# A change to a kernel

A Trainium2 kernel in raw Bass. Each change is traced through the code before it is run; then its result is given, and at the end why.

## The inputs

From the reference program:

~~~python
kernel_name = 'mk_gnn_preln_d2_gnn_r8_8ed162'
~~~

The reference program's inputs, by name, type and shape:

~~~text
x: float32 [12500, 32]
src: int32 [412500]
dst: int32 [412500]
edge_attr_4: float32 [412500, 4]
edge_attr_8: float32 [412500, 8]
L0_gnn_W: float32 [64, 32]
L0_gnn_b: float32 [32]
L1_gnn_W1: float32 [8, 64]
L1_gnn_b1: float32 [64]
L1_gnn_W2: float32 [64, 64]
L1_gnn_b2: float32 [64]
L1_gnn_W3: float32 [64, 256]
L1_gnn_b3: float32 [256]
L1_gnn_Ws: float32 [8, 8]
L1_gnn_Wv: float32 [8, 8]
~~~

## The kernel

This version passes the check below.

~~~python
import concourse.bass as bass
from concourse import mybir
from contextlib import ExitStack
N = 12500
E = 412500
F = 32
MUL = 8
HR = 64
NB = 8
NTP = 4 * MUL * MUL
EPS = 1e-5
P = 128
C = 12
CHUNK = P * C
S = -(-E // CHUNK)
TWICE = S * CHUNK - E
MASKED = TWICE // C
assert TWICE % C == 0 and S % 2 == 1
PAIRS = C // 2
W = 56
NWIN = -(-N // W)
NPAD = N + W
GRP = 4
NG = C // GRP
B = MUL * MUL
TW = 7 * B
NP = 125
NJ = N // NP
QB = P // F
NQ = NJ // QB
JB = 15
JC = 16
K_ID, K_IOTA, K_COMB, K_THR = 0, P, P + W, P + W + 2 * F
K_ALL = K_THR + NWIN
def constants():
    import numpy as np
    k = np.zeros((P, K_ALL), np.float32)
    k[:, K_ID:K_ID + P] = np.eye(P)
    k[:, K_IOTA:K_IOTA + W] = np.arange(W)
    scale = 1.0 / np.sqrt(2.0 * MUL) / np.sqrt(16.0)
    for w in range(MUL):
        for i in range(3):
            col = K_COMB + F + MUL + w * 3 + i
            if i > 0:
                k[(i - 1) * MUL + w, col] = scale
            k[(3 + i) * MUL + w, col] = scale
        for u in range(MUL):
            k[w * MUL + u, K_COMB + w] = scale
            k[B + w * MUL + u, K_COMB + w] = scale / np.sqrt(3.0)
            k[B + w * MUL + u, K_COMB + F + MUL + w * 3] = scale
    k[:, K_THR:] = np.arange(1, NWIN + 1) * W
    return k
def walk(eng, passes, step, at_start, at_end=None):
    even, odd = (S + 1) // 2, S // 2
    with eng.Fori(0, passes) as r:
        at_start(r)
        step(r=r, n=r * S, s=0, slot=0, use=r * even, then=r * odd)
        with eng.Fori(0, (S - 3) // 2) as i:
            step(r=r, n=r * S + i * 2 + 1, s=i * 2 + 1, slot=1, use=r * odd + i, then=r * even + i + 1)
            step(r=r, n=r * S + i * 2 + 2, s=i * 2 + 2, slot=0, use=r * even + i + 1, then=r * odd + i + 1)
        step(r=r, n=r * S + (S - 2), s=S - 2, slot=1, use=r * odd + (odd - 1), then=r * even + (even - 1))
        step(r=r, n=r * S + (S - 1), s=S - 1, slot=0, use=r * even + (even - 1), then=None)
        if at_end is not None:
            at_end(r)
def is_first(s):
    return isinstance(s, int) and s == 0
def is_last(s):
    return isinstance(s, int) and s == S - 1
def edges_of(s, a):
    if isinstance(s, int):
        rows = a[min(s * CHUNK, E - CHUNK):min(s * CHUNK, E - CHUNK) + CHUNK]
    else:
        rows = a[bass.ds(s * CHUNK, CHUNK)]
    if len(rows.shape) == 1:
        return rows.rearrange("(p c) -> p c", c=C)
    return rows.rearrange("(p c) k -> p (c k)", c=C)
def gnn(nc, x, src, dst, ea4, ea8, w0, b0, w1, b1, w2, b2, w3, b3, ws, wv, consts, out):
    f32, i32 = mybir.dt.float32, mybir.dt.int32
    ALU, ACT, AX = mybir.AluOpType, mybir.ActivationFunctionType, mybir.AxisListType
    with ExitStack() as ctx:
        ctx.enter_context(nc.allow_non_contiguous_dma(reason="the small weights and tables, once"))
        def sb(name, shape, dt=f32):
            return ctx.enter_context(nc.sbuf_tensor(name, shape, dt))
        def sem(name):
            return ctx.enter_context(nc.semaphore(name))
        x_sb = sb("x_sb", [P, NJ, F])
        h_sb = sb("h_sb", [P, NJ, F])
        lin_sb = sb("lin_sb", [P, NJ, F])
        work = sb("work", [P, NG * GRP * TW])
        stat = sb("stat", [P, 3, NJ])
        rcount = sb("rcount", [P, NJ])
        hT = sb("hT", [P, 2, NP])
        agg_t = sb("agg_t", [P, NPAD])
        agg_m = sb("agg_m", [P, NPAD])
        dst_all = agg_t[:, 0:3 * CHUNK].bitcast(i32).rearrange("p (q e) -> p q e", q=3)
        low = sb("low", [P, 3])
        span = sb("span", [P, 3])
        base0 = sb("base0", [P, S])
        base = sb("base", [P, S])
        base_at = sb("base_at", [1, S], i32)
        span_row = sb("span_row", [1, 3 * P])
        over = sb("over", [1, NWIN])
        widest = sb("widest", [1, 2])
        npass = sb("npass", [1, 1], i32)
        src_sb = sb("src_sb", [P, 2, C], i32)
        dst_sb = sb("dst_sb", [P, 2, C], i32)
        sh_sb = sb("sh_sb", [P, 2, C, 4])
        rad_sb = sb("rad_sb", [P, 2, C * NB])
        local = sb("local", [P, C])
        onehot = sb("onehot", [P, 2, C, W])
        rows = sb("rows", [P, 2, C, 2 * F])
        shared = sb("shared", [P, 2 * C * 2 * 3 * MUL + C * 3 * MUL])
        act1 = shared[:, 0:PAIRS * P].rearrange("p (a q e) -> p a q e", a=2, q=3)
        radT = shared[0:C * NB, PAIRS * P:PAIRS * P + P]
        n_coef = 2 * C * 3 * MUL
        coef = shared[:, 0:n_coef].rearrange("p (a c g u) -> p a c g u", a=2, c=C, g=3)
        coef_v = shared[:, n_coef:2 * n_coef].rearrange("p (a c i u) -> p a c i u", a=2, c=C, i=3)
        dots = shared[:, 2 * n_coef:].rearrange("p (c u i) -> p c u i", c=C, i=3)
        hidden = sb("hidden", [P, 2, C * P])
        act2 = hidden[:, :, 0:PAIRS * P]
        act2_1 = hidden[0:HR + 1]
        prod = work[:].rearrange("p (a t k) -> p a t k", a=NG, t=GRP)
        k_sb = sb("k_sb", [P, K_ALL])
        ident = k_sb[:, K_ID:K_ID + P]
        w_self0 = sb("w_self0", [P, P])
        w_self1 = sb("w_self1", [P, P])
        w_mean = sb("w_mean", [P, F + 1])
        bias0 = sb("bias0", [P, F])
        w1_sb = sb("w1_sb", [C * NB, PAIRS, P])
        w2_sb = sb("w2_sb", [P, P])
        lin_flat = lin_sb[:].rearrange("p j f -> p (j f)")
        w3_raw = lin_flat[0:HR + 1, 0:NTP]
        w3_sb = sb("w3_sb", [HR + 1, NTP])
        b1_sb = sb("b1_sb", [P, 1])
        b2_sb = sb("b2_sb", [P, 1])
        ps = ctx.enter_context(nc.psum_tensor("ps", [P, 8, 512], f32))
        PS_IN, PS_H = 6, 7
        PS_M, PS_T = 6, 7
        h_dram = [nc.dram_tensor(f"h{k}_dram", [N, F], f32, kind="Internal").ap() for k in range(2)]
        act2_dram = nc.dram_tensor("act2_dram", [S, HR, PAIRS, 2, P], f32, kind="Internal").ap()
        low_dram = nc.dram_tensor("low_dram", [3 * P], f32, kind="Internal").ap()
        span_dram = nc.dram_tensor("span_dram", [3 * P], f32, kind="Internal").ap()
        zeroed, zeroed2 = sem("zeroed"), sem("zeroed2")
        x_in, k_in, weights_in, dst_in = sem("x_in"), sem("k_in"), sem("weights_in"), sem("dst_in")
        prep, ones = sem("prep"), sem("ones")
        spans, spans_out, spans_in = sem("spans"), sem("spans_out"), sem("spans_in")
        tables = sem("tables")
        norm, squared, rooted = sem("norm"), sem("squared"), sem("rooted")
        h_ready, h_out = sem("h_ready"), sem("h_out")
        turned, hT_ready, self_ready, self_used = sem("turned"), sem("hT_ready"), sem("self_ready"), sem("self_used")
        summed, node_step, out_ready, out_sent = sem("summed"), sem("node_step"), sem("out_ready"), sem("out_sent")
        pool_go = sem("pool_go")
        class Layer:
            def __init__(self, k):
                self.start = sem(f"start{k}")
                self.src_in = [sem(f"src_in{k}{a}") for a in range(2)]
                self.dst_in = [sem(f"dst_in{k}{a}") for a in range(2)]
                self.rad_in = [sem(f"rad_in{k}{a}") for a in range(2)]
                self.rows_in = [sem(f"rows_in{k}{a}") for a in range(2)]
                self.based = sem(f"based{k}")
                self.masked = sem(f"masked{k}")
                self.onehot = sem(f"onehot{k}")
                self.scattered = sem(f"scattered{k}")
                self.added = sem(f"added{k}")
                self.tick = sem(f"tick{k}")
                self.shifted = sem(f"shifted{k}")
        L0, L1 = Layer(0), Layer(1)
        turned_in, radT_done = sem("turned_in"), sem("radT_done")
        hid1, act1_done, hid2, act2_done = sem("hid1"), sem("act1_done"), sem("hid2"), sem("act2_done")
        scaled, dotted, coef_done = sem("scaled"), sem("dotted"), sem("coef_done")
        act2_out = [sem(f"act2_out{a}") for a in range(2)]
        act2_in = [sem(f"act2_in{a}") for a in range(2)]
        tpw, prod_a, prod_b, reduced, feats = sem("tpw"), sem("prod_a"), sem("prod_b"), sem("reduced"), sem("feats")
        block = ctx.enter_context(nc.Block())
        NW = QB * 5 + 2 + C + 2 * 3 + 2
        def hidden_of(s):
            at = act2_dram[s:s + 1] if isinstance(s, int) else act2_dram[bass.ds(s, 1)]
            return at.rearrange("a h q b e -> h (a q) b e")
        @block.sync
        def _(sp):
            sp.dma_start(x_sb[0:NP], x.rearrange("(p j) f -> p j f", j=NJ)).then_inc(x_in, 16)
            sp.dma_start(k_sb[:], consts).then_inc(k_in, 16)
            sp.wait_ge(zeroed2, 1)
            full = 2 * P
            sp.dma_start(dst_all[:, 0:2], dst[0:full * CHUNK].rearrange("(q p e) -> p q e", q=2, e=CHUNK)).then_inc(dst_in, 16)
            sp.dma_start(dst_all[0:S - 1 - full, 2], dst[full * CHUNK:(S - 1) * CHUNK].rearrange("(p e) -> p e", e=CHUNK)).then_inc(dst_in, 16)
            sp.dma_start(dst_all[S - 1 - full:S - full, 2], dst[E - CHUNK:E].rearrange("(p e) -> p e", e=CHUNK)).then_inc(dst_in, 16)
            sp.wait_ge(zeroed, 1)
            for q in range(QB):
                sp.dma_start(w_self0[q * F:q * F + F, q * F:q * F + F], w0[0:F]).then_inc(weights_in, 16)
                sp.dma_start(w_self1[q * F:q * F + MUL, q * F:q * F + MUL], ws).then_inc(weights_in, 16)
                for i in range(3):
                    at = q * F + MUL + i
                    sp.dma_start(w_self1[at:at + 3 * MUL - 2:3, at:at + 3 * MUL - 2:3], wv).then_inc(weights_in, 16)
            sp.dma_start(w_mean[64:64 + F, 0:F], w0[F:2 * F]).then_inc(weights_in, 16)
            sp.dma_start(bias0[:], b0.unsqueeze(0).broadcast_to([P, F])).then_inc(weights_in, 16)
            for c in range(C):
                sp.dma_start(w1_sb[c * NB:c * NB + NB, c // 2, (c % 2) * HR:(c % 2) * HR + HR], w1).then_inc(weights_in, 16)
            for a in range(2):
                half = slice(a * HR, a * HR + HR)
                sp.dma_start(w2_sb[half, half], w2).then_inc(weights_in, 16)
                sp.dma_start(b1_sb[half], b1.unsqueeze(1)).then_inc(weights_in, 16)
                sp.dma_start(b2_sb[half], b2.unsqueeze(1)).then_inc(weights_in, 16)
            sp.dma_start(w3_raw[0:HR], w3).then_inc(weights_in, 16)
            sp.dma_start(w3_raw[HR:HR + 1], b3.unsqueeze(0)).then_inc(weights_in, 16)
            sp.wait_ge(spans, 3)
            sp.dma_start(low_dram.rearrange("(q p) -> p q", q=3), low[:]).then_inc(spans_out, 16)
            sp.dma_start(span_dram.rearrange("(q p) -> p q", q=3), span[:]).then_inc(spans_out, 16)
            sp.wait_ge(spans_out, 32)
            sp.dma_start(base0[:], low_dram[0:S].unsqueeze(0).broadcast_to([P, S])).then_inc(spans_in, 16)
            sp.dma_start(span_row[:], span_dram.unsqueeze(0)).then_inc(spans_in, 16)
            sp.wait_ge(h_ready, 1)
            sp.dma_start(h_dram[0].rearrange("(p j) f -> p j f", j=NJ), h_sb[0:NP]).then_inc(h_out, 16)
            sp.wait_ge(tables, 1)
            passes = sp.value_load(npass[0:1, 0:1], min_val=1, max_val=NWIN)
            def load0(r, n, s, slot, use, then):
                sp.wait_ge(L0.added, n + 1)
                sp.dma_start(src_sb[:, slot], edges_of(s, src)).then_inc(L0.src_in[slot], 16)
                sp.dma_start(dst_sb[:, slot], edges_of(s, dst)).then_inc(L0.dst_in[slot], 16)
                sp.dma_start(rad_sb[:, slot], edges_of(s, ea8)).then_inc(L0.rad_in[slot], 16)
            walk(sp, passes, load0, lambda r: sp.wait_ge(L0.start, r + 1))
            sp.wait_ge(h_ready, 2)
            sp.dma_start(h_dram[1].rearrange("(p j) f -> p j f", j=NJ), h_sb[0:NP]).then_inc(h_out, 16)
            sp.wait_ge(act2_out[0], passes * (32 * ((S + 1) // 2)) + 32)
            sp.sem_inc(L1.tick)
            sp.wait_ge(act2_out[1], passes * (32 * (S // 2)) + 32)
            sp.sem_inc(L1.tick)
            def load1(r, n, s, slot, use, then):
                sp.wait_ge(scaled, n + 1)
                sp.dma_start(src_sb[:, slot], edges_of(s, src)).then_inc(L1.src_in[slot], 16)
                sp.wait_ge(tpw, n * NG + NG)
                sp.dma_start(act2_1[0:HR, slot], hidden_of(s).rearrange("h q b e -> h (q b e)")).then_inc(act2_in[slot], 16)
                sp.wait_ge(feats, n * NG + NG)
                sp.dma_start(dst_sb[:, slot], edges_of(s, dst)).then_inc(L1.dst_in[slot], 16)
                sp.dma_start(sh_sb[:, slot].rearrange("p c k -> p (c k)"), edges_of(s, ea4)).then_inc(L1.dst_in[slot], 16)
            walk(sp, passes, load1, lambda r: sp.wait_ge(L1.start, r + 1))
            for half in range(2):
                sp.wait_ge(out_ready, half + 1)
                js = slice(half * (NJ // 2), (half + 1) * (NJ // 2))
                sp.dma_start(out.rearrange("(p j) f -> p j f", j=NJ)[:, js], x_sb[0:NP, js]).then_inc(out_sent, 16)
            sp.wait_ge(out_sent, 32)
        @block.gpsimd
        def _(pool):
            pool.wait_ge(tables, 1)
            passes = pool.value_load(npass[0:1, 0:1], min_val=1, max_val=NWIN)
            for k, L in enumerate((L0, L1)):
                pool.wait_ge(h_out, 16 * (k + 1))
                pool.sem_inc(pool_go)
                def gather(r, n, s, slot, use, then):
                    pool.wait_ge(L.src_in[slot], use * 16 + 16)
                    pool.sem_inc(L.tick)
                    if k == 0:
                        pool.wait_ge(L.scattered, n + 1)
                        pool.sem_inc(L.tick)
                    else:
                        pool.wait_ge(scaled, n + 1)
                        pool.sem_inc(L.tick)
                        pool.wait_ge(dotted, n + 1)
                        pool.sem_inc(L.tick)
                    for c in range(C):
                        pool.indirect_dma_start(
                            out=rows[:, slot, c, 0:F], out_offset=None, in_=h_dram[k],
                            in_offset=bass.IndirectOffsetOnAxis(ap=src_sb[:, slot, c:c + 1], axis=0),
                            bounds_check=N - 1, oob_is_err=False).then_inc(L.rows_in[slot], 16)
                def start(r):
                    pool.wait_ge(L.start, r + 1)
                    pool.sem_inc(L.tick)
                walk(pool, passes, gather, start)
        @block.scalar
        def _(act):
            def norm_help(k):
                act.wait_ge(norm, 7 * k + 3)
                nc.scalar.activation(work[0:NP, 0:NJ * F], h_sb[0:NP].rearrange("p j f -> p (j f)"), ACT.Square).then_inc(squared, 1)
                act.wait_ge(norm, 7 * k + 5)
                nc.scalar.activation(stat[0:NP, 2], stat[0:NP, 1], ACT.Sqrt).then_inc(rooted, 1)
            def self_help(k):
                for q in range(NQ):
                    act.wait_ge(turned, k * NQ + q + 1)
                    if q + k * NQ >= 2:
                        act.wait_ge(self_ready, k * NQ + q - 1)
                    nc.scalar.activation(hT[:, q % 2], ps[:, q % 2, 0:NP], ACT.Copy).then_inc(hT_ready, 1)
            norm_help(0)
            self_help(0)
            act.sem_inc(act2_done, 1)
            for a in range(2):
                act.sem_inc(act2_out[a], 32)
            act.wait_ge(tables, 1)
            passes = act.value_load(npass[0:1, 0:1], min_val=1, max_val=NWIN)
            def mlp(r, n, s, slot, use, then):
                act.wait_ge(turned_in, n + 1)
                nc.scalar.activation(radT, ps[0:C * NB, PS_IN, 384:512], ACT.Copy).then_inc(radT_done, 1)
                for half in range(2):
                    act.wait_ge(hid1, n * 2 + (half + 1))
                    nc.scalar.activation(act1[:, half].rearrange("p q e -> p (q e)"), ps[:, PS_IN, 0:384], ACT.Silu,
                                         bias=b1_sb[:, 0:1]).then_inc(act1_done, 1)
                    act.wait_ge(hid2, n * 2 + (half + 1))
                    if half == 0:
                        act.wait_ge(act2_out[slot], use * 32 + 32)
                    nc.scalar.activation(act2[:, slot, half * 3 * P:(half + 1) * 3 * P], ps[:, PS_H, 0:384],
                                         ACT.Silu, bias=b2_sb[:, 0:1]).then_inc(act2_done, 1)
                act.wait_ge(act2_done, n * 2 + 3)
                for b in range(2):
                    act.dma_start(hidden_of(s)[:, :, b], act2[b * HR:(b + 1) * HR, slot].rearrange("h (q e) -> h q e", e=P)
                                  ).then_inc(act2_out[slot], 16)
            walk(act, passes, mlp, lambda r: act.wait_ge(L0.start, r + 1))
            norm_help(1)
            self_help(1)
            act.sem_inc(scaled, 2)
            def scale(r, n, s, slot, use, then):
                act.wait_ge(L1.rows_in[slot], use * (16 * C) + 16 * C)
                act.wait_ge(L1.dst_in[slot], use * 32 + 32)
                act.wait_ge(prod_b, n * NG + NG)
                nc.scalar.activation(coef[:, slot, :, 0], rows[:, slot, :, 0:MUL], ACT.Copy)
                for c in range(C):
                    nc.scalar.activation(coef[:, slot, c, 1], rows[:, slot, c, 0:MUL], ACT.Copy,
                                         scale=sh_sb[:, slot, c, 0:1])
                    last_scale = nc.scalar.activation(
                        coef_v[:, slot, c], rows[:, slot, c, MUL:F].rearrange("p (u i) -> p i u", i=3), ACT.Copy,
                        scale=sh_sb[:, slot, c, 0:1])
                last_scale.then_inc(scaled, 1)
            walk(act, passes, scale, lambda r: act.wait_ge(L1.start, r + 1))
        @block.vector
        def _(dve):
            nc.vector.memset(dst_all[:, 2], 0).then_inc(zeroed2, 1)
            for t in (w_self0, w_self1, w_mean, w1_sb, w2_sb):
                nc.vector.memset(t[:], 0.0)
            nc.vector.memset(rows[:], 0.0)
            nc.vector.memset(agg_m[:], 0.0).then_inc(zeroed, 1)
            dve.wait_ge(zeroed, 1)
            nc.vector.memset(rows[:, :, :, F:F + 1], 1.0)
            nc.vector.memset(w_mean[96:97, F:F + 1], 1.0).then_inc(zeroed, 1)
            dve.wait_ge(zeroed, 2)
            def layer_norm(k):
                xv, hv, n0 = x_sb[0:NP], h_sb[0:NP], 7 * k
                mean, var, root = (stat[0:NP, a] for a in range(3))
                nc.vector.tensor_reduce(mean, xv, AX.X, ALU.add).then_inc(norm, 1)
                dve.wait_ge(norm, n0 + 1)
                nc.vector.tensor_scalar(mean, mean, 1.0 / F, None, ALU.mult).then_inc(norm, 1)
                dve.wait_ge(norm, n0 + 2)
                nc.vector.tensor_tensor(hv, xv, mean.unsqueeze(2).broadcast_to([NP, NJ, F]), ALU.subtract).then_inc(norm, 1)
                dve.wait_ge(squared, k + 1)
                nc.vector.tensor_reduce(var, work[0:NP, 0:NJ * F].rearrange("p (j f) -> p j f", f=F), AX.X, ALU.add).then_inc(norm, 1)
                dve.wait_ge(norm, n0 + 4)
                nc.vector.tensor_scalar(var, var, 1.0 / F, EPS, ALU.mult, ALU.add).then_inc(norm, 1)
                dve.wait_ge(rooted, k + 1)
                nc.vector.reciprocal(mean, root).then_inc(norm, 1)
                dve.wait_ge(norm, n0 + 6)
                nc.vector.tensor_tensor(hv, hv, mean.unsqueeze(2).broadcast_to([NP, NJ, F]), ALU.mult).then_inc(norm, 1)
                dve.wait_ge(norm, n0 + 7)
                nc.vector.tensor_scalar(hv, hv, 0.0, None, ALU.max).then_inc(h_ready, 1)
            def own_part(k):
                for q in range(NQ):
                    dve.wait_ge(self_ready, k * NQ + q + 1)
                    js = slice(q * QB, q * QB + QB)
                    got = ps[0:NP, 2 + q % 2, 0:P].rearrange("p (j f) -> p j f", f=F)
                    add = bias0[0:NP].unsqueeze(1).broadcast_to([NP, QB, F]) if k == 0 else x_sb[0:NP, js]
                    nc.vector.tensor_tensor(lin_sb[0:NP, js], got, add, ALU.add).then_inc(self_used, 1)
            dve.wait_ge(x_in, 16)
            layer_norm(0)
            dve.wait_ge(dst_in, 48)
            nc.vector.tensor_reduce(low[:], dst_all, AX.X, ALU.min).then_inc(spans, 1)
            nc.vector.tensor_reduce(span[:], dst_all, AX.X, ALU.max).then_inc(spans, 1)
            dve.wait_ge(spans, 2)
            nc.vector.tensor_tensor(span[:], span[:], low[:], ALU.subtract).then_inc(spans, 1)
            dve.wait_ge(spans_in, 32)
            nc.vector.tensor_reduce(widest[:, 0:1], span_row[:], AX.X, ALU.max).then_inc(prep, 1)
            dve.wait_ge(prep, 1)
            dve.wait_ge(k_in, 16)
            nc.vector.tensor_scalar(over[:], k_sb[0:1, K_THR:K_THR + NWIN], widest[:, 0:1], None, ALU.is_le).then_inc(prep, 1)
            dve.wait_ge(prep, 2)
            nc.vector.tensor_reduce(widest[:, 1:2], over[:], AX.X, ALU.add).then_inc(prep, 1)
            dve.wait_ge(prep, 3)
            nc.vector.tensor_scalar(npass[:], widest[:, 1:2], 1.0, None, ALU.add).then_inc(prep, 1)
            nc.vector.tensor_copy(base_at[:], base0[0:1]).then_inc(prep, 1)
            nc.vector.tensor_copy(base[:], base0[:]).then_inc(prep, 1)
            dve.wait_ge(prep, 6)
            nc.vector.memset(agg_t[:], 0.0).then_inc(tables, 1)
            dve.wait_ge(weights_in, 16 * NW)
            nc.vector.tensor_scalar(w_self1[:], w_self1[:], MUL ** -0.5, None, ALU.mult).then_inc(prep, 1)
            for g, own in enumerate((2, 0, 1, 3)):
                nc.vector.tensor_copy(w3_sb[:, g * B:(g + 1) * B].rearrange("p (w u) -> p w u", w=MUL),
                                      w3_raw[:, own * B:(own + 1) * B].rearrange("p (u w) -> p w u", w=MUL)).then_inc(prep, 1)
            dve.wait_ge(prep, 11)
            own_part(0)
            passes = dve.value_load(npass[0:1, 0:1], min_val=1, max_val=NWIN)
            iota = k_sb[:, K_IOTA:K_IOTA + W].unsqueeze(1).broadcast_to([P, C, W])
            def one_hot(L, r, n, s, slot, between=None):
                start = base[:, s:s + 1] if isinstance(s, int) else base[:, bass.ds(s, 1)]
                nc.vector.tensor_tensor(local[:], dst_sb[:, slot], start.broadcast_to([P, C]), ALU.subtract).then_inc(L.based, 1)
                if between is not None:
                    between()
                dve.wait_ge(L.based, n + 1)
                if is_last(s):
                    nc.vector.memset(local[0:MASKED], -1.0).then_inc(L.masked, 1)
                    dve.wait_ge(L.masked, r + 1)
                nc.vector.tensor_tensor(onehot[:, slot], iota, local[:].unsqueeze(2).broadcast_to([P, C, W]),
                                        ALU.is_equal).then_inc(L.onehot, 1)
            def window(s):
                at = base_at[0:1, s:s + 1] if isinstance(s, int) else base_at[0:1, bass.ds(s, 1)]
                return dve.value_load(at, min_val=0, max_val=N)
            def next_windows(L, each, credit):
                def at_end(r):
                    dve.wait_ge(L.added, (r + 1) * (S * each) + credit)
                    nc.vector.tensor_scalar(base[:], base[:], float(W), None, ALU.add).then_inc(L.shifted, 1)
                    dve.wait_ge(L.shifted, r * 2 + 1)
                    nc.vector.tensor_scalar(base_at[:], base[0:1], float(N), None, ALU.min).then_inc(L.shifted, 1)
                    dve.wait_ge(L.shifted, r * 2 + 2)
                    dve.sem_inc(L.start)
                return at_end
            dve.sem_inc(L0.added, 2)
            dve.sem_inc(L0.start)
            def sum_rows(r, n, s, slot, use, then):
                dve.wait_ge(L0.dst_in[slot], use * 16 + 16)
                dve.wait_ge(L0.scattered, n + 1)
                one_hot(L0, r, n, s, slot)
                at = window(s)
                dve.wait_ge(L0.scattered, n + 3)
                dve.wait_ge(L0.added, n + 2)
                cols = agg_m[64:128, bass.ds(at, W)]
                nc.vector.tensor_tensor(cols, cols, ps[64:128, slot, 0:W], ALU.add).then_inc(L0.added, 1)
            walk(dve, passes, sum_rows, lambda r: None, next_windows(L0, 1, 2))
            nb = -(-NJ // JB)
            for b in range(nb):
                js = slice(b * JB, min(NJ, b * JB + JB))
                wide = js.stop - js.start
                got = ps[0:NP, b, 0:wide * (F + 1)].rearrange("p (j f) -> p j f", f=F + 1)
                if b == 0:
                    dve.wait_ge(h_out, 16)
                    nc.vector.tensor_copy(base_at[:], base0[0:1])
                    nc.vector.tensor_copy(base[:], base0[:]).then_inc(prep, 1)
                dve.wait_ge(summed, b + 1)
                nc.vector.tensor_scalar(rcount[0:NP, js], got[:, :, F], 1.0, None, ALU.max).then_inc(node_step, 1)
                dve.wait_ge(node_step, 5 * b + 1)
                nc.vector.reciprocal(rcount[0:NP, js], rcount[0:NP, js]).then_inc(node_step, 1)
                dve.wait_ge(node_step, 5 * b + 2)
                h = h_sb[0:NP, js]
                nc.vector.tensor_tensor(h, got[:, :, 0:F], rcount[0:NP, js].unsqueeze(2).broadcast_to([NP, wide, F]),
                                        ALU.mult).then_inc(node_step, 1)
                dve.wait_ge(node_step, 5 * b + 3)
                nc.vector.tensor_tensor(h, h, lin_sb[0:NP, js], ALU.add).then_inc(node_step, 1)
                dve.wait_ge(node_step, 5 * b + 4)
                nc.vector.scalar_tensor_tensor(out=x_sb[0:NP, js], in0=h, scalar=0.0, in1=x_sb[0:NP, js],
                                               op0=ALU.max, op1=ALU.add).then_inc(node_step, 1)
            dve.wait_ge(node_step, 5 * nb)
            layer_norm(1)
            own_part(1)
            dve.wait_ge(prep, 12)
            nc.vector.memset(prod[:, :, :, 0:B], 0.0)
            nc.vector.memset(agg_m[64:128], 0.0)
            dve.wait_ge(act2_out[0], passes * (32 * ((S + 1) // 2)) + 32)
            dve.wait_ge(act2_out[1], passes * (32 * (S // 2)) + 32)
            nc.vector.memset(hidden[HR:HR + 1], 1.0).then_inc(ones, 1)
            dve.sem_inc(feats, 2 * NG)
            dve.sem_inc(prod_b, 2 * NG)
            dve.sem_inc(dotted, 2)
            dve.sem_inc(L1.added, 1)
            dve.sem_inc(L1.start)
            def weights_of(g):
                return ps[:, 2 * g:2 * g + 2].rearrange("p b (t k) -> p (b t) k", k=NTP)
            def add_window(n_added, at):
                dve.wait_ge(L1.added, n_added * 2 + 1)
                for agg, bank in ((agg_t, PS_T), (agg_m, PS_M)):
                    cols = agg[:, bass.ds(at, W)]
                    nc.vector.tensor_tensor(cols, cols, ps[:, bank, 0:W], ALU.add).then_inc(L1.added, 1)
            def products(r, n, s, slot, use, then):
                before = None if is_first(s) else window(s - 1)
                here = window(s) if is_last(s) else None
                dve.wait_ge(L1.dst_in[slot], use * 32 + 32)
                def vectors_by_sh1():
                    dve.wait_ge(L1.rows_in[slot], use * (16 * C) + 16 * C)
                    nc.vector.tensor_tensor(
                        dots[:], rows[:, slot, :, MUL:F].rearrange("p c (u i) -> p c u i", i=3),
                        sh_sb[:, slot, :, 1:4].unsqueeze(2).broadcast_to([P, C, MUL, 3]), ALU.mult).then_inc(dotted, 1)
                one_hot(L1, r, n, s, slot, vectors_by_sh1)
                dve.wait_ge(dotted, n + 3)
                nc.vector.tensor_reduce(coef[:, slot, :, 2], dots[:], AX.X, ALU.add).then_inc(coef_done, 1)
                def times_scalars(g):
                    m, ts = n * NG + g, slice(g * GRP, g * GRP + GRP)
                    dve.wait_ge(tpw, m + 1 + 2 * NG)
                    dve.wait_ge(L1.scattered, m + 1)
                    if g == 0:
                        dve.wait_ge(coef_done, n + 1)
                        dve.wait_ge(scaled, n + 3)
                    nc.vector.tensor_tensor(
                        prod[:, g, :, 4 * B:7 * B].rearrange("p t (g w u) -> p t g w u", g=3, w=MUL),
                        weights_of(g)[:, :, 0:3 * B].rearrange("p t (g w u) -> p t g w u", g=3, w=MUL),
                        coef[:, slot, ts].unsqueeze(3).broadcast_to([P, GRP, 3, MUL, MUL]), ALU.mult).then_inc(prod_a, 1)
                def times_vectors(g):
                    ts = slice(g * GRP, g * GRP + GRP)
                    nc.vector.tensor_tensor(
                        prod[:, g, :, B:4 * B].rearrange("p t (i w u) -> p t i w u", i=3, w=MUL),
                        weights_of(g)[:, :, 3 * B:4 * B].rearrange("p t (w u) -> p t w u", w=MUL).unsqueeze(2).broadcast_to([P, GRP, 3, MUL, MUL]),
                        coef_v[:, slot, ts].unsqueeze(3).broadcast_to([P, GRP, 3, MUL, MUL]), ALU.mult).then_inc(prod_b, 1)
                def sum_over_u(g):
                    m = n * NG + g
                    dve.wait_ge(prod_a, m + 1)
                    dve.wait_ge(prod_b, m + 1 + 2 * NG)
                    nc.vector.tensor_reduce(
                        prod[:, g, :, 0:3 * MUL], prod[:, g, :, 2 * B:5 * B].rearrange("p t (k u) -> p t k u", u=MUL),
                        AX.X, ALU.add).then_inc(reduced, 1)
                def times_sh1(g):
                    ts = slice(g * GRP, g * GRP + GRP)
                    dve.wait_ge(reduced, n * NG + g + 1)
                    nc.vector.tensor_tensor(
                        prod[:, g, :, 3 * MUL:6 * MUL].rearrange("p t (i w) -> p t i w", i=3),
                        prod[:, g, :, 2 * MUL:3 * MUL].unsqueeze(2).broadcast_to([P, GRP, 3, MUL]),
                        sh_sb[:, slot, ts, 1:4].unsqueeze(3).broadcast_to([P, GRP, 3, MUL]), ALU.mult).then_inc(feats, 1)
                times_scalars(0)
                times_vectors(0)
                for g in range(1, NG):
                    times_scalars(g)
                    sum_over_u(g - 1)
                    times_vectors(g)
                    if g == 1 and not is_first(s):
                        dve.wait_ge(L1.scattered, n * NG + 3)
                        add_window(n - 1, before)
                    times_sh1(g - 1)
                sum_over_u(NG - 1)
                times_sh1(NG - 1)
                if is_last(s):
                    dve.wait_ge(L1.scattered, n * NG + NG + 3)
                    add_window(n, here)
            walk(dve, passes, products, lambda r: None, next_windows(L1, 2, 1))
            nb = -(-NJ // JC)
            dve.wait_ge(self_used, 2 * NQ)
            for b in range(nb):
                js = slice(b * JC, min(NJ, b * JC + JC))
                wide = js.stop - js.start
                dve.wait_ge(summed, -(-NJ // JB) + b + 1)
                ins = nc.vector.tensor_tensor(x_sb[0:NP, js], ps[0:NP, b, 0:wide * F].rearrange("p (j f) -> p j f", f=F),
                                              lin_sb[0:NP, js], ALU.add)
                if b in (3, nb - 1):
                    ins.then_inc(out_ready, 1)
        @block.tensor
        def _(pe):
            pe.wait_ge(k_in, 16)
            pe.wait_ge(weights_in, 16 * NW)
            pe.wait_ge(zeroed, 2)
            def own_part(k):
                wt = w_self0 if k == 0 else w_self1
                def product(q):
                    pe.wait_ge(hT_ready, k * NQ + q + 1)
                    if k * NQ + q >= 2:
                        pe.wait_ge(self_used, k * NQ + q - 1)
                    nc.tensor.matmul(ps[0:NP, 2 + q % 2, 0:P], hT[:, q % 2], wt[:], start=True, stop=True).then_inc(self_ready, 1)
                pe.wait_ge(h_ready, k + 1)
                for q in range(NQ):
                    if q >= 2:
                        pe.wait_ge(hT_ready, k * NQ + q - 1)
                    nc.tensor.transpose(ps[:, q % 2, 0:NP], h_sb[0:NP, q * QB:q * QB + QB].rearrange("p j f -> p (j f)"),
                                        k_sb[0:NP, K_ID:K_ID + NP]).then_inc(turned, 1)
                    if q >= 1:
                        product(q - 1)
                product(NQ - 1)
            own_part(0)
            pe.sem_inc(L0.scattered, 2)
            pe.wait_ge(tables, 1)
            passes = pe.value_load(npass[0:1, 0:1], min_val=1, max_val=NWIN)
            pe.wait_ge(self_used, NQ)
            def turn_in(n, slot, use):
                pe.wait_ge(L0.rad_in[slot], use * 16 + 16)
                nc.tensor.transpose(ps[0:C * NB, PS_IN, 384:512], rad_sb[:, slot], ident).then_inc(turned_in, 1)
            def hidden1(n, half):
                if half == 0:
                    pe.wait_ge(radT_done, n + 1)
                else:
                    pe.wait_ge(act1_done, n * 2 + 1)
                for q in range(3):
                    ins = nc.tensor.matmul(ps[:, PS_IN, q * P:q * P + P], w1_sb[:, half * 3 + q], radT, start=True, stop=True)
                ins.then_inc(hid1, 1)
            def hidden2(n, half):
                pe.wait_ge(act1_done, n * 2 + half + 1)
                pe.wait_ge(act2_done, n * 2 + half + 1)
                nc.tensor.matmul(ps[:, PS_H, 0:3 * P], w2_sb[:], act1[:, half].rearrange("p q e -> p (q e)"),
                                 start=True, stop=True).then_inc(hid2, 1)
            def sum_rows(r, n, s, slot, use, then):
                turn_in(n, slot, use)
                for half in range(2):
                    hidden1(n, half)
                    hidden2(n, half)
                pe.wait_ge(L0.rows_in[slot], use * (16 * C) + 16 * C)
                pe.wait_ge(L0.onehot, n + 1)
                pe.wait_ge(L0.added, n + 1)
                for c in range(C):
                    ins = nc.tensor.matmul(ps[64:128, slot, 0:W], rows[:, slot, c], onehot[:, slot, c],
                                           start=(c == 0), stop=(c == C - 1))
                ins.then_inc(L0.scattered, 1)
            walk(pe, passes, sum_rows, lambda r: pe.wait_ge(L0.start, r + 1))
            pe.wait_ge(L0.start, passes + 1)
            for b in range(-(-NJ // JB)):
                for j in range(b * JB, min(NJ, b * JB + JB)):
                    at = (j - b * JB) * (F + 1)
                    ins = nc.tensor.matmul(ps[0:NP, b, at:at + F + 1], agg_m[64:128, j:j + NJ * (NP - 1) + 1:NJ],
                                           w_mean[64:128], start=True, stop=True)
                ins.then_inc(summed, 1)
            pe.wait_ge(prep, 11)
            own_part(1)
            pe.wait_ge(self_used, 2 * NQ)
            pe.sem_inc(L1.scattered, 3)
            pe.sem_inc(tpw, 2 * NG)
            pe.wait_ge(ones, 1)
            def weights(n, g, slot, use):
                if g == 0:
                    pe.wait_ge(act2_in[slot], use * 16 + 16)
                pe.wait_ge(prod_b, n * NG + (NG + 1 + g))
                for t in range(GRP):
                    tile = (g * GRP + t) * P
                    ins = nc.tensor.matmul(ps[:, 2 * g + t // 2, (t % 2) * NTP:(t % 2 + 1) * NTP],
                                           act2_1[:, slot, tile:tile + P], w3_sb[:], start=True, stop=True)
                ins.then_inc(tpw, 1)
            def scatter(n, g, slot):
                if g == 0:
                    pe.wait_ge(L1.onehot, n + 1)
                    pe.wait_ge(L1.added, n * 2 + 1)
                pe.wait_ge(feats, n * NG + g + 1 + 2 * NG)
                for t in range(GRP):
                    c = g * GRP + t
                    flags = dict(start=(c == 0), stop=(c == C - 1))
                    nc.tensor.matmul(ps[:, PS_T, 0:W], prod[:, g, t, 5 * B:7 * B], onehot[:, slot, c], **flags)
                    ins = nc.tensor.matmul(ps[:, PS_M, 0:W], prod[:, g, t, 0:2 * B], onehot[:, slot, c], **flags)
                ins.then_inc(L1.scattered, 1)
            def start(r):
                pe.wait_ge(L1.start, r + 1)
                weights(r * S, 0, 0, r * ((S + 1) // 2))
                weights(r * S, 1, 0, None)
            def group_steps(r, n, s, slot, use, then):
                weights(n, 2, slot, None)
                scatter(n, 0, slot)
                for g in range(2):
                    if not is_last(s):
                        weights(n + 1, g, 1 - slot, then)
                    scatter(n, g + 1, slot)
            walk(pe, passes, group_steps, start)
            pe.wait_ge(L1.start, passes + 1)
            for b in range(-(-NJ // JC)):
                for j in range(b * JC, min(NJ, b * JC + JC)):
                    at = (j - b * JC) * F
                    cols = slice(j, j + NJ * (NP - 1) + 1, NJ)
                    nc.tensor.matmul(ps[0:NP, b, at:at + F], agg_t[:, cols], k_sb[:, K_COMB:K_COMB + F], start=True, stop=False)
                    ins = nc.tensor.matmul(ps[0:NP, b, at:at + F], agg_m[:, cols], k_sb[:, K_COMB + F:K_COMB + 2 * F],
                                           start=False, stop=True)
                ins.then_inc(summed, 1)
_INS = ['x', 'src', 'dst', 'edge_attr_4', 'edge_attr_8', 'L0_gnn_W', 'L0_gnn_b', 'L1_gnn_W1', 'L1_gnn_b1', 'L1_gnn_W2',
        'L1_gnn_b2', 'L1_gnn_W3', 'L1_gnn_b3', 'L1_gnn_Ws', 'L1_gnn_Wv']
def kernel(**inputs):
    import numpy as np
    import concourse.bacc as bacc
    from concourse.bass_utils import run_bass_kernel_spmd
    nc = bacc.Bacc("TRN2", target_bir_lowering=False, num_devices=1)
    arrays, args = {}, []
    for name in _INS:
        arrays[f"in_{name}"] = np.ascontiguousarray(inputs[name])
    arrays["in_constants"] = constants()
    for name, a in arrays.items():
        args.append(nc.dram_tensor(name, a.shape, mybir.dt.from_np(a.dtype), kind="ExternalInput").ap())
    args.append(nc.dram_tensor("out_x", (N, F), mybir.dt.float32, kind="ExternalOutput").ap())
    gnn(nc, *args)
    result = run_bass_kernel_spmd(nc, [arrays], core_ids=[0])
    return result.results[0]["out_x"]
~~~

## The check

Each version is built for the chip and then run in the instruction-level simulator with its race detector on. The run must end, and the outputs must be finite and agree with the reference within bounds. A version can fail by a data race, a semaphore race, a deadlock, NaN or inf, wrong values, a read of memory that it has not written, or a refusal by the build. The simulator fills memory that was never written with NaN and refuses most reads of bytes that still belong to an earlier tile.

## Change 1, to the kernel above

~~~diff
--- before.py
+++ after.py
@@ -55,15 +55,15 @@
     with eng.Fori(0, passes) as r:
         at_start(r)
         step(r=r, n=r * S, s=0, slot=0, use=r * even, then=r * odd)
+        step(r=r, n=r * S + 1, s=1, slot=1, use=r * odd, then=r * even + 1)
         with eng.Fori(0, (S - 3) // 2) as i:
-            step(r=r, n=r * S + i * 2 + 1, s=i * 2 + 1, slot=1, use=r * odd + i, then=r * even + i + 1)
             step(r=r, n=r * S + i * 2 + 2, s=i * 2 + 2, slot=0, use=r * even + i + 1, then=r * odd + i + 1)
-        step(r=r, n=r * S + (S - 2), s=S - 2, slot=1, use=r * odd + (odd - 1), then=r * even + (even - 1))
+            step(r=r, n=r * S + i * 2 + 3, s=i * 2 + 3, slot=1, use=r * odd + i + 1, then=r * even + i + 2)
         step(r=r, n=r * S + (S - 1), s=S - 1, slot=0, use=r * even + (even - 1), then=None)
         if at_end is not None:
             at_end(r)
-def is_first(s):
-    return isinstance(s, int) and s == 0
+def is_early(s):
+    return isinstance(s, int) and s < 2
 def is_last(s):
     return isinstance(s, int) and s == S - 1
 def edges_of(s, a):
@@ -83,10 +83,11 @@
             return ctx.enter_context(nc.sbuf_tensor(name, shape, dt))
         def sem(name):
             return ctx.enter_context(nc.semaphore(name))
-        x_sb = sb("x_sb", [P, NJ, F])
-        h_sb = sb("h_sb", [P, NJ, F])
+        nodes = sb("nodes", [P, 2 * NJ * F])
+        x_sb = nodes[:, 0:NJ * F].rearrange("p (j f) -> p j f", f=F)
+        h_sb = nodes[:, NJ * F:].rearrange("p (j f) -> p j f", f=F)
         lin_sb = sb("lin_sb", [P, NJ, F])
-        work = sb("work", [P, NG * GRP * TW])
+        work = sb("work", [P, C * TW])
         stat = sb("stat", [P, 3, NJ])
         rcount = sb("rcount", [P, NJ])
         hT = sb("hT", [P, 2, NP])
@@ -119,7 +120,7 @@
         hidden = sb("hidden", [P, 2, C * P])
         act2 = hidden[:, :, 0:PAIRS * P]
         act2_1 = hidden[0:HR + 1]
-        prod = work[:].rearrange("p (a t k) -> p a t k", a=NG, t=GRP)
+        prod = [t[:, 0:C * TW].rearrange("p (c k) -> p c k", c=C) for t in (work, nodes)]
         k_sb = sb("k_sb", [P, K_ALL])
         ident = k_sb[:, K_ID:K_ID + P]
         w_self0 = sb("w_self0", [P, P])
@@ -445,7 +446,9 @@
             layer_norm(1)
             own_part(1)
             dve.wait_ge(prep, 12)
-            nc.vector.memset(prod[:, :, :, 0:B], 0.0)
+            dve.wait_ge(h_out, 32)
+            for t in prod:
+                nc.vector.memset(t[:, :, 0:B], 0.0)
             nc.vector.memset(agg_m[64:128], 0.0)
             dve.wait_ge(act2_out[0], passes * (32 * ((S + 1) // 2)) + 32)
             dve.wait_ge(act2_out[1], passes * (32 * (S // 2)) + 32)
@@ -463,9 +466,10 @@
                     cols = agg[:, bass.ds(at, W)]
                     nc.vector.tensor_tensor(cols, cols, ps[:, bank, 0:W], ALU.add).then_inc(L1.added, 1)
             def products(r, n, s, slot, use, then):
-                before = None if is_first(s) else window(s - 1)
-                here = window(s) if is_last(s) else None
+                before2 = None if is_early(s) else window(s - 2)
+                before, here = (window(s - 1), window(s)) if is_last(s) else (None, None)
                 dve.wait_ge(L1.dst_in[slot], use * 32 + 32)
+                dve.wait_ge(L1.scattered, n * NG + NG)
                 def vectors_by_sh1():
                     dve.wait_ge(L1.rows_in[slot], use * (16 * C) + 16 * C)
                     nc.vector.tensor_tensor(
@@ -474,36 +478,37 @@
                 one_hot(L1, r, n, s, slot, vectors_by_sh1)
                 dve.wait_ge(dotted, n + 3)
                 nc.vector.tensor_reduce(coef[:, slot, :, 2], dots[:], AX.X, ALU.add).then_inc(coef_done, 1)
+                if not is_early(s):
+                    add_window(n - 2, before2)
                 def times_scalars(g):
                     m, ts = n * NG + g, slice(g * GRP, g * GRP + GRP)
                     dve.wait_ge(tpw, m + 1 + 2 * NG)
-                    dve.wait_ge(L1.scattered, m + 1)
                     if g == 0:
                         dve.wait_ge(coef_done, n + 1)
                         dve.wait_ge(scaled, n + 3)
                     nc.vector.tensor_tensor(
-                        prod[:, g, :, 4 * B:7 * B].rearrange("p t (g w u) -> p t g w u", g=3, w=MUL),
+                        prod[slot][:, ts, 4 * B:7 * B].rearrange("p t (g w u) -> p t g w u", g=3, w=MUL),
                         weights_of(g)[:, :, 0:3 * B].rearrange("p t (g w u) -> p t g w u", g=3, w=MUL),
                         coef[:, slot, ts].unsqueeze(3).broadcast_to([P, GRP, 3, MUL, MUL]), ALU.mult).then_inc(prod_a, 1)
                 def times_vectors(g):
                     ts = slice(g * GRP, g * GRP + GRP)
                     nc.vector.tensor_tensor(
-                        prod[:, g, :, B:4 * B].rearrange("p t (i w u) -> p t i w u", i=3, w=MUL),
+                        prod[slot][:, ts, B:4 * B].rearrange("p t (i w u) -> p t i w u", i=3, w=MUL),
                         weights_of(g)[:, :, 3 * B:4 * B].rearrange("p t (w u) -> p t w u", w=MUL).unsqueeze(2).broadcast_to([P, GRP, 3, MUL, MUL]),
                         coef_v[:, slot, ts].unsqueeze(3).broadcast_to([P, GRP, 3, MUL, MUL]), ALU.mult).then_inc(prod_b, 1)
                 def sum_over_u(g):
-                    m = n * NG + g
+                    m, ts = n * NG + g, slice(g * GRP, g * GRP + GRP)
                     dve.wait_ge(prod_a, m + 1)
                     dve.wait_ge(prod_b, m + 1 + 2 * NG)
                     nc.vector.tensor_reduce(
-                        prod[:, g, :, 0:3 * MUL], prod[:, g, :, 2 * B:5 * B].rearrange("p t (k u) -> p t k u", u=MUL),
+                        prod[slot][:, ts, 0:3 * MUL], prod[slot][:, ts, 2 * B:5 * B].rearrange("p t (k u) -> p t k u", u=MUL),
                         AX.X, ALU.add).then_inc(reduced, 1)
                 def times_sh1(g):
                     ts = slice(g * GRP, g * GRP + GRP)
                     dve.wait_ge(reduced, n * NG + g + 1)
                     nc.vector.tensor_tensor(
-                        prod[:, g, :, 3 * MUL:6 * MUL].rearrange("p t (i w) -> p t i w", i=3),
-                        prod[:, g, :, 2 * MUL:3 * MUL].unsqueeze(2).broadcast_to([P, GRP, 3, MUL]),
+                        prod[slot][:, ts, 3 * MUL:6 * MUL].rearrange("p t (i w) -> p t i w", i=3),
+                        prod[slot][:, ts, 2 * MUL:3 * MUL].unsqueeze(2).broadcast_to([P, GRP, 3, MUL]),
                         sh_sb[:, slot, ts, 1:4].unsqueeze(3).broadcast_to([P, GRP, 3, MUL]), ALU.mult).then_inc(feats, 1)
                 times_scalars(0)
                 times_vectors(0)
@@ -511,14 +516,13 @@
                     times_scalars(g)
                     sum_over_u(g - 1)
                     times_vectors(g)
-                    if g == 1 and not is_first(s):
-                        dve.wait_ge(L1.scattered, n * NG + 3)
-                        add_window(n - 1, before)
                     times_sh1(g - 1)
                 sum_over_u(NG - 1)
                 times_sh1(NG - 1)
                 if is_last(s):
-                    dve.wait_ge(L1.scattered, n * NG + NG + 3)
+                    dve.wait_ge(L1.scattered, n * NG + 2 * NG)
+                    add_window(n - 1, before)
+                    dve.wait_ge(L1.scattered, n * NG + 3 * NG)
                     add_window(n, here)
             walk(dve, passes, products, lambda r: None, next_windows(L1, 2, 1))
             nb = -(-NJ // JC)
@@ -596,13 +600,12 @@
             pe.wait_ge(prep, 11)
             own_part(1)
             pe.wait_ge(self_used, 2 * NQ)
-            pe.sem_inc(L1.scattered, 3)
+            pe.sem_inc(L1.scattered, 2 * NG)
             pe.sem_inc(tpw, 2 * NG)
             pe.wait_ge(ones, 1)
             def weights(n, g, slot, use):
                 if g == 0:
                     pe.wait_ge(act2_in[slot], use * 16 + 16)
-                pe.wait_ge(prod_b, n * NG + (NG + 1 + g))
                 for t in range(GRP):
                     tile = (g * GRP + t) * P
                     ins = nc.tensor.matmul(ps[:, 2 * g + t // 2, (t % 2) * NTP:(t % 2 + 1) * NTP],
@@ -616,20 +619,24 @@
                 for t in range(GRP):
                     c = g * GRP + t
                     flags = dict(start=(c == 0), stop=(c == C - 1))
-                    nc.tensor.matmul(ps[:, PS_T, 0:W], prod[:, g, t, 5 * B:7 * B], onehot[:, slot, c], **flags)
-                    ins = nc.tensor.matmul(ps[:, PS_M, 0:W], prod[:, g, t, 0:2 * B], onehot[:, slot, c], **flags)
+                    nc.tensor.matmul(ps[:, PS_T, 0:W], prod[slot][:, c, 5 * B:7 * B], onehot[:, slot, c], **flags)
+                    ins = nc.tensor.matmul(ps[:, PS_M, 0:W], prod[slot][:, c, 0:2 * B], onehot[:, slot, c], **flags)
                 ins.then_inc(L1.scattered, 1)
             def start(r):
                 pe.wait_ge(L1.start, r + 1)
                 weights(r * S, 0, 0, r * ((S + 1) // 2))
                 weights(r * S, 1, 0, None)
+                weights(r * S, 2, 0, None)
             def group_steps(r, n, s, slot, use, then):
-                weights(n, 2, slot, None)
+                if not is_last(s):
+                    pe.wait_ge(prod_b, n * NG + 3 * NG)
+                    weights(n + 1, 0, 1 - slot, then)
+                    weights(n + 1, 1, 1 - slot, None)
                 scatter(n, 0, slot)
-                for g in range(2):
-                    if not is_last(s):
-                        weights(n + 1, g, 1 - slot, then)
-                    scatter(n, g + 1, slot)
+                if not is_last(s):
+                    weights(n + 1, 2, 1 - slot, None)
+                scatter(n, 1, slot)
+                scatter(n, 2, slot)
             walk(pe, passes, group_steps, start)
             pe.wait_ge(L1.start, passes + 1)
             for b in range(-(-NJ // JC)):
~~~

### Trace

1. The diff, hunk by hunk.
   - `walk`: s=1 is peeled out (slot 1). The loop body becomes slot 0 then slot 1. `is_first` becomes `is_early` (s < 2).
   - Buffers: `x_sb` and `h_sb` become views of one `nodes` tile. `prod` becomes two views of 12*448 columns, `work` and `nodes`.
   - DVE setup: a wait on `h_out` 32, then two memsets of columns 0:64 in each row of `prod`.
   - `products`: window n-2 is added early. One wait `L1.scattered >= n*NG+NG` replaces the wait per group. `prod[slot]` replaces `prod[:, g]`. The last step adds n-1 and n.
   - PE: `L1.scattered` is seeded with 6, `prod_b` is waited once per step, weights run one chunk ahead, and `scatter` reads `prod[slot]`.

2. `walk` by hand. S=269, even=135, odd=134. s=0 has slot 0, use 0, then 0. s=1 has slot 1, use 0, then 1. At i=0, s=2 has use 1, then 1, and s=3 has use 1, then 2. At i=132, s=266 has use 133, then 133, and s=267 has use 133, then 134. s=268 has use 134. Each chunk is visited once, and each `then` equals the next chunk's use. `edges_of` at s=267 ends at 268*1536=411648, inside 412500. `window(s - 2)` covers columns 0 to 266 of 269.

3. Sizes and shapes. `nodes` has 2*100*32=6400 columns, exactly the sum of the two tiles it replaces, and `prod[1]` needs 5376. `work` keeps 5376, so SBUF does not grow. The views keep shape [P, 100, 32], so `x_sb[0:NP, js]` and the merging rearranges stay dense, with partitions from dim 0.

4. `prod[1]` covers all of `x_sb` (0:3200) and `h_sb` up to its column 2176. Is either still needed?
   - `h_sb`: the store to `h_dram[1]` is closed by `dve.wait_ge(h_out, 32)`. Only two DMAs increment that semaphore, so 32 means both have landed. The PE transposes finished before `hT_ready`, and DVE has waited for every `self_ready` in `own_part(1)`. ACT's Square preceded `squared`.
   - `x_sb`: its last use as data is `add = ... x_sb[0:NP, js]` in `own_part(1)`, which folds it into `lin_sb`. The final loop only writes `x_sb`, from PSUM and `lin_sb`.

5. One close spot: the last `own_part(1)` add reads columns 3072:3200, and the memset of row 7 of `prod[1]` writes 3136:3200. No wait on `self_used` stands between. Is that an unordered pair? Both are VectorE instructions, the read is the earlier, and the memset of `prod[0]` lies between them. The Trainium skill's PSUM page says the VectorE queue is strict FIFO, and its VectorE page measures stale results for a read after a write, not for a write after a read. That page says one intervening DVE operation removes even the measured hazard. The order holds on the engine. How strictly the detector treats such a pair is the remaining doubt.

6. Are all bytes read from `prod[1]` written first? `scatter` reads 0:128 and 320:448. Columns 0:24 come from `sum_over_u`, 24:48 from `times_sh1`, 48:64 from the memset, 64:256 from `times_vectors` and 256:448 from `times_scalars`, all on 128 partitions. The memsets precede the `hidden` memset that raises `ones`, which PE awaits before any weights.

7. Reuse of `prod[slot]` and `onehot[slot]`. `L1.scattered` starts at 6 and gains 3 per chunk. `n * NG + NG` = 3n+3 = 6+3(n-1), so chunks 0 to n-2 have been scattered. The wait precedes `one_hot` and every `prod` write. At n=0 and n=1 the seed satisfies it, and at n=2 it needs 9, which is chunk 0. The removed wait per group is covered.

8. Banks 6 and 7. In step n, `add_window(n - 2)` reads chunk n-2's sums, complete by step 7. PE starts chunk n-1 with `pe.wait_ge(L1.added, ...)` at 2(n-1)+1=2n-1. The seed 1 plus two adds per window through n-2 gives exactly 2n-1. So `start=True` of chunk n-1 cannot clear or collide with the bank before both reads finish. Chunk 0 needs 1, which is the seed; chunk 1 needs 3, which is window 0, added in step 2.

9. Banks 0 to 5. `weights` lost its own wait. `group_steps` waits `prod_b >= 3n+9`; seed 6 plus 3(n+1) gives 3n+9, so all three `times_vectors` of chunk n are complete. Each `times_scalars` precedes its `times_vectors` on the FIFO engine, so the reads of these banks are over before `weights(n + 1, 0..2)`. On a new pass, `start` waits `L1.start`, raised after every window was added. For r=0, the earlier bank users are closed by `self_used` 2*NQ and the seeds.

10. Deadlock? PE step n issues weights n+1 for groups 0 and 1 first. Then `scatter(n, 0)` needs window n-1, which DVE adds in step n+1 before asking for any `tpw`. DVE step n+1 first needs scatters through n-1 (3n+6), finished by PE step n-1. Group 2 of weights n+1 comes after `scatter(n, 0)`, while DVE needs it only in `times_scalars(2)`, after the add. No cycle arises.

11. Feeding DMAs and ACT. `load1` for chunk n+1 asks for `scaled` n+2, `tpw` 3n+6 and `feats` 3n+6, each meaning chunk n-1 is done, all available before PE step n needs `act2_in`. The `hidden` slot has been read by weights n-1 by then. `scale` waits `prod_b` 3n+3, chunks through n-2, which frees `coef_v[slot]`. The gather waits `scaled` and `dotted` n+1, so `rows[slot]` is free.

12. Pass end. At s=268, n=268: `add_window(266)` comes early. Then a wait of 3n+6=810 means chunk 267 is scattered, and it is added. That gives `added` 2*268+1=537, the value `scatter(268, 0)` awaits. A wait of 3n+9=813 then admits window 268. `added` reaches 539 = 269*2+1, matching `next_windows`. The next pass's s=0 and s=1 skip the early add, since nothing is pending.

13. Last reads of the shared tile. The final loop writes `x_sb` after `summed`, which follows `L1.start` and the last `scattered` wait, so no scatter still reads `nodes`. Numbers are unchanged: each window is added once at its own start column.

14. Weighing: no cycle, stale read or bank overlap was found. The riskiest new access is the scattering of `prod[1]` laid over the node arrays, closed by `dve.wait_ge(h_out, 32)` and `dve.wait_ge(L1.scattered, n * NG + NG)`. The remaining doubt is the same-engine write after read of step 5. The forecast is a pass.

Verdict before the run: it passes the check (chance of passing: 84 in 100).

### Result

The version failed with a data race.

~~~text
RaceCondition: Single-core race (core 0)
WRITE(nodes) without proper synchronization with prior op READ(nodes) which is DVE instruction #938, but this WRITE is only synchronized with DVE instructions through #936.
Prior Instruction I-1988 : DVE TensorTensor wait:S[self_ready]>=50 out=[dt.float32@lin_sb_set+3072:[[3200, 125], [1, 128]]] in=[dt.float32@ps_set+1024:[[4096, 125], [1, 128]], dt.float32@nodes_set+3072:[[6400, 125], [1, 128]]] op=AluOpType.add  update:S[self_used]++1
Current Instruction I-1992 : DVE Memset out=[dt.float32@nodes_set:[[6400, 128], [448, 12], [1, 64]]] mode=Const constant=0 
~~~

## Trying a fix

Step 5 named this pair. I-1988, DVE #938, reads columns 3072:3200 of `nodes`; row 7 of Memset I-1992 writes 3136:3200. DVE is synchronized only through #936, so the memset needs a wait for the last add's `self_used` increment, the fiftieth (2 * 25).

~~~diff
--- before.py
+++ after.py
@@ -448,4 +448,5 @@
             dve.wait_ge(prep, 12)
             dve.wait_ge(h_out, 32)
+            dve.wait_ge(self_used, 2 * NQ)
             for t in prod:
                 nc.vector.memset(t[:, :, 0:B], 0.0)
~~~

`self_used` gains one per add, 25 in each `own_part`, so 50 is reached only once #938 has completed, and both memsets come after that. All fifty increments are already issued, so the wait cannot deadlock, and it takes no space. Later reuse of `nodes` is closed by `scattered` and `feats`. A second race in the reordered scatter or window adds, hidden by this early stop, is the remaining risk. Chance of passing: 88 in 100.

The patched version passed the check.

The run confirms that the race between the last add and the memset is gone, and the check found no second fault behind it; the patched version was not run on a chip. The patch cures the fault. It also holds the memset of `work`, which did not need it; a wait between the two memsets would spare that. The later `dve.wait_ge(self_used, 2 * NQ)` before the final loop is now redundant.

## Why change 1 failed

The deciding rule comes from the message: queue order is not accepted as synchronization for a write after a read between two VectorE instructions. A completed semaphore wait or an explicit drain has to cover the read. In the passing kernel `x_sb` was its own tile, so this memset touched only `work`.

On a chip harm is unlikely (not run). The VectorE queue is strict FIFO, and the memset of `work` lies between the pair.

The trace in hindsight. Step 5 reached the exact pair and the right columns, then closed it with "The order holds on the engine." It took the strict FIFO queue as completion order and left the detector as a "remaining doubt" without counting what DVE had been synchronized with.

The counting was available. Before the product that raises `self_ready` to 50, PE waits for `self_used` k * NQ + q - 1 = 25 + 24 - 1 = 48, so that wait carries DVE two adds short. `prep` 12 and `h_out` 32 bring nothing later. The printed code also puts `dve.wait_ge(self_used, 2 * NQ)` before the final loop overwrites `x_sb`, and waits on DVE's own `norm` and `node_step` between dependent VectorE operations. The new memset had no such wait.

Step 4 established that the add is the last use of `x_sb` as data but asked only whether the data was still needed, not whether that read was ordered. Step 14 names `dve.wait_ge(h_out, 32)` and `dve.wait_ge(L1.scattered, n * NG + NG)` as closing the new use of the node arrays, but neither orders the last `x_sb` read before the memset.

To carry over. When a change makes a VectorE instruction write a new buffer laid over an old one, check that each earlier access of the bytes to be overwritten is covered by a completed semaphore wait, direct or carried through another engine, before the overwrite, even an access by VectorE itself, where an explicit drain between the two instructions also serves. Count how far the earlier waits carry transitively, since here they stopped two instructions short.
